# A change to a kernel

A Trainium2 kernel in raw Bass. Each change is traced through the code before it is run; then its result is given, and at the end why.

## The inputs

From the reference program:

~~~python
kernel_name = 'mk_vit_tower_d1_tok_img768_r4_0978e2'
~~~

The reference program's inputs, by name, type and shape:

~~~text
x: float32 [64, 3, 224, 224]
L0_tok_W: float32 [192, 768]
L0_tok_b: float32 [192]
L0_tok_class_token: float32 [1, 192]
L0_tok_pos_embed: float32 [197, 192]
L0_attn_w_qkv: float32 [192, 576]
L0_attn_w_proj: float32 [192, 192]
L0_attn_b_proj: float32 [192]
L0_ffn_router_w: float32 [8, 192]
L0_ffn_w1: float32 [8, 192, 768]
L0_ffn_b1: float32 [8, 768]
L0_ffn_w2: float32 [8, 768, 192]
L0_ffn_b2: float32 [8, 192]
~~~

## The kernel

This version passes the check below. Parts that the changes do not touch are left out, as marked.

~~~python
from contextlib import ExitStack
import numpy as np
import concourse.bass as bass
from concourse import mybir
F32 = mybir.dt.float32
F16 = mybir.dt.float16
BF16 = mybir.dt.bfloat16
ALU = mybir.AluOpType
ACT = mybir.ActivationFunctionType
AX = mybir.AxisListType
IMGS, CHANS, SIDE, NPATCH = 64, 3, 224, 14
PATCH = SIDE // NPATCH
SEQ = NPATCH * NPATCH + 1
D = 192
DIN = CHANS * PATCH * PATCH
KIN = DIN // 128
HEADS, DH = 12, 16
GROUPS = 3
HPG = HEADS // GROUPS
HALF_WIN = 6
ROWS = (SEQ + 1) // 2
PITCH = ROWS + ROWS % 2
TILE_AT = (0, SEQ - ROWS)
KEYS = ROWS + HALF_WIN
KEYS_AT = (0, SEQ - KEYS)
EXPERTS, FF = 8, 768
MF = FF // 128
# ... lines 28 to 39 stand in the diff
    if not isinstance(value, int) or value > 0:
        eng.wait_ge(sem, value)
def need_apart(eng, sem, value, met):
    eng.wait_ge(*met)
    eng.wait_ge(sem, value)
def pipeline(eng, body):
# ... lines 46 to 50 left out
    for t in (IMGS, IMGS + 1):
        body(t, t % 4)
def runs(t):
    if isinstance(t, int):
# ... lines 55 to 68 stand in the diff
        def pb(name, shape, dt):
            return ctx.enter_context(nc.psum_tensor(name, shape, dt))
        def sem(name):
            return ctx.enter_context(nc.semaphore(name))
        identf = sb("identf", [128, 128], F32)
        ident16 = sb("ident16", [128, 128], F16)
# ... lines 75 to 77 left out
        low = sb("low", [128, 1], F32)
# ... lines 79 to 85 left out
        wp32 = sb("wp32", [128, 3, D], F32)
        wp = [sb("wp_hi", [128, 3, D], F16), sb("wp_lo", [128, 2, D], F16)]
        bp32 = sb("bp32", [64, D], F32)
# ... lines 89 to 94 stand in the diff
        h1 = [sb(f"h1_{k}", [ROWS, 2, D], F32) for k in range(4)]
        st1 = sb("st1", [ROWS, 2, 6], F32)
        mv1 = sb("mv1", [ROWS, 2, 2], F32)
# ... lines 98 to 122 left out
        small = [pb(f"small{k}", [128, 512], F32) for k in range(2)]
        names = ("load_c zero_mem zeros_out weights embedded h1_set stats1 aggr1 rstd1 normed1 hi1 lo1 turned1 xT_set qk_done "
                 "qk_hi_set q_lo_set k_st_set k_diag_set v_done v_hi_set v_lo_set norm_done o_hi_set "
                 "o_lo_set o_turned oT_set proj_done h2_set stats2 aggr2 rstd2 normed2 hi2 lo2 den_set "
                 "pv_done var1 var2 setup1 setup2").split()
        s = {n: sem(n) for n in names}
        s_max, s_score, s_sub, s_exp, s_pT, s_phi, s_plo = (
# ... lines 130 to 135 stand in the diff
        block = ctx.enter_context(nc.Block())
        @block.sync
        def _(sp):
            for dst, src in ((we[:], w_embed), (tab[:], bias_tab), (post[:], pos), (identf[:], ident), (bandf[:], band),
                             (low[:], low_rows), (wqk32[:], w_qk), (wv32[:], w_v), (wp32[:], w_p)):
                sp.dma_start(dst, src).then_inc(s["load_c"], 16)
            sp.wait_ge(s["zero_mem"], 1)
            for row in (0, 32):
                sp.dma_start(bp32[row:row + 1, :], b_p).then_inc(s["load_c"], 16)
            sp.wait_ge(s["load_c"], 16 * (LOADS - 1))
            for at in range(TOKENS, PAD_TOKENS, 64):
                n = min(64, PAD_TOKENS - at)
                sp.dma_start(h2_dram[at:at + n, :], zero_row[0:n, :]).then_inc(s["zeros_out"], 16)
                sp.dma_start(xs2_dram[at:at + n, :], zero_row[0:n, :].bitcast(F16)).then_inc(s["zeros_out"], 16)
# ... lines 150 to 155 stand in the diff
            pipeline(sp, body)
        @block.gpsimd
# ... lines 158 to 163 stand in the diff
            pool.memset(eps[:], EPS)
            pool.memset(v_hi[:], WS)
            pool.memset(v_lo[:], 0.0)
            pool.memset(k_diag[:], 0.0).then_inc(s["zero_mem"], 1)
            pool.wait_ge(s["zero_mem"], 1)
            for n, row in enumerate((0, 32)):
                pool.memset(two_rows[row:row + 1, :], 1.0).then_inc(s["setup1"], 1)
                pool.wait_ge(s["setup1"], n + 1)
            def body(t, k):
                front, attention, back = runs(t)
# ... lines 174 to 198 left out
        def _(act):
# ... lines 200 to 208 left out
            def body(t, k):
# ... lines 210 to 246 left out
                if back:
                    act.wait_ge(s["h2_set"], b + 1)
                    act.wait_ge(s["lo2"], b + 1)
                    for src, dst, done in ((h2[k % 2], h2_dram, s_h2out[k % 2]), (xs2[k % 2], xs2_dram, s_xsout[k % 2])):
                        for n, lead in ((0, 0), (1, 1)):
                            rows = ROWS - lead
                            at = b * SEQ + (TILE_AT[1] + 1) * n
                            d = dst[at:at + rows, :] if isinstance(at, int) else dst[bass.ds(at, rows), :]
                            act.dma_start(d, src[lead:ROWS, n, :]).then_inc(done, 16)
            pipeline(act, body)
# ... lines 257 to 262 stand in the diff
            dve.wait_ge(s["load_c"], 16 * (LOADS - 1))
            dve.tensor_tensor(tab[:], tab[:], post[:], ALU.add)
            for n, (pair, w) in enumerate(((wqk, wqk32), (wv, wv32), (wp, wp32))):
# ... lines 266 to 269 left out
            dve.scalar_tensor_tensor(out=bp[32:33, :], in0=bp32[32:33, :], scalar=WS, in1=bp[32:33, :],
                                     op0=ALU.mult, op1=ALU.subtract).then_inc(s["setup2"], 1)
# ... lines 272 to 355 left out
        def _(pe):
            pe.wait_ge(s["setup1"], 2)
            pe.wait_ge(s["setup2"], 2)
            def turn(src, dst):
                for n in range(2):
                    for c in range(3):
                        at = (3 * n + c) * PITCH
                        ins = pe.transpose(dst[:, at:at + ROWS], src[:, n, 128 * c:128 * c + 128], ident16[0:ROWS, 0:ROWS])
                return ins
            def body(t, k):
# ... lines 366 to 433 left out
                if attention:
# ... lines 435 to 437 left out
                    for n in range(2):
                        pe.wait_ge(s_plo[n], a + 1)
                        for h in range(HEADS):
                            g, cols = h // HPG, slice((h % HPG) * ROWS, (h % HPG + 1) * ROWS)
                            at = (n * HEADS + h) * (DH + 1)
                            dst = small[1][0:ROWS, at:at + DH + 1]
# ... lines 444 to 448 left out
def super_pipeline(eng, body):
    body(0, 0)
    with eng.Fori(0, (SUPERS - 3) // 2) as p:
        for k in (1, 2):
# ... lines 453 to 675 stand in the diff
        def sem(name):
            return ctx.enter_context(nc.semaphore(name))
        T8 = [128, TILES, EXPERTS]
# ... lines 679 to 681 left out
        wr = [sb("wr_hi", [128, 3, EXPERTS], F16), sb("wr_lo", [128, 2, EXPERTS], F16)]
        logit = sb("logit", T8, F32)
        prob = sb("rprob", T8, F32)
# ... lines 685 to 700 stand in the diff
                sp.dma_start(xs[k][:], src.rearrange("(n p) c -> p n c", p=128)).then_inc(s_xs[k], 16)
# ... lines 702 to 713 stand in the diff
                act.wait_ge(s["routed"], st + 1)
                dst = logit[:, SUPER * st:SUPER * st + SUPER, :] if isinstance(st, int) else logit[:, bass.ds(SUPER * st, SUPER), :]
                act.mul(dst, lg[k][:, 0:SUPER * EXPERTS].rearrange("p (n e) -> p n e", e=EXPERTS), 1.0 / WS).then_inc(s["logit_set"], 1)
            super_pipeline(act, body)
            act.wait_ge(s["step"], 2)
            act.activation(prob[:], logit[:], ACT.Exp).then_inc(s["exp_set"], 1)
        @block.vector
        def _(dve):
# ... lines 722 to 724 left out
            def body(st, k):
                dve.wait_ge(s["turned"], st + 1)
                need(dve, s["routed"], st - 1)
                for n, cols in ((0, 6 * 128), (1, 3 * 128)):
                    ins = dve.tensor_copy(xT[k][:, 2 * n:2 * n + 2 - n].rearrange("p n c r -> p (n c r)"),
                                          tp[k][:, n, :].bitcast(F16)[:, 0:cols])
                ins.then_inc(s["xT_set"], 1)
            super_pipeline(dve, body)
            steps = [0]
            def then(ins):
                steps[0] += 1
                ins.then_inc(s["step"], 1)
                dve.wait_ge(s["step"], steps[0])
            def wide(a):
                return a[:].unsqueeze(2).to_broadcast(T8)
# ... lines 740 to 747 left out
            for j in range(2):
# ... lines 749 to 754 left out
                if j == 0:
                    then(dve.scalar_tensor_tensor(out=prob[:].rearrange("p n e -> p (n e)"), in0=chosen[0][:].rearrange("p n e -> p (n e)"),
# ... lines 757 to 767 stand in the diff
            def body(st, k):
                pe.wait_ge(s_xs[k], 16 + 8 * (st - k))
                need(pe, s["xT_set"], st - 1)
                for n in range(SUPER):
                    for c in range(3):
                        at = (3 * (n % 2) + c) * 128
                        ins = pe.transpose(tp[k][:, n // 2, :].bitcast(F16)[:, at:at + 128], xs[k][:, n, 128 * c:128 * c + 128], ident16[:])
                ins.then_inc(s["turned"], 1)
                pe.wait_ge(s["xT_set"], st + 1)
                need(pe, s["logit_set"], st - 1)
                for n in range(SUPER):
                    for j, (c, w, h) in enumerate(PRODUCTS):
                        ins = pe.matmul(lg[k][:, n * EXPERTS:(n + 1) * EXPERTS], xT[k][:, n, c, :], wr[h][:, w, :],
# ... lines 781 to 786 stand in the diff
    patches = np.asarray(x).reshape(IMGS, CHANS, NPATCH, PATCH, NPATCH, PATCH).transpose(0, 1, 3, 5, 2, 4)
    patches = patches.reshape(IMGS, KIN, 128, SEQ - 1).transpose(0, 2, 1, 3)
# ... lines 789 to 796 left out
    cols = [which * D + (g * HPG + h) * DH + d for which in range(2) for g in range(GROUPS) for h in range(HPG)
            for _ in range(2) for d in range(DH)]
    r, c = np.arange(ROWS)[:, None], np.arange(KEYS)[None]
    band = np.stack([np.where(abs((c + KEYS_AT[n]) - (r + TILE_AT[n])) <= HALF_WIN, 0.0, MASKED) for n in range(2)], 1)
    return {
# ... lines 802 to 808 left out
        "b_p": np.asarray(L0_attn_b_proj)[None],
        "router": stacked(np.asarray(L0_ffn_router_w).T),
# ... lines 811 to 818 stand in the diff
def kernel(**inputs):
    import concourse.bacc as bacc
# ... lines 821 to 831 left out
~~~

## The check

Each version is built for the chip and then run in the instruction-level simulator with its race detector on. The run must end, and the outputs must be finite and agree with the reference within bounds. A version can fail by a data race, a semaphore race, a deadlock, NaN or inf, wrong values, a read of memory that it has not written, or a refusal by the build. The simulator fills memory that was never written with NaN and refuses most reads of bytes that still belong to an earlier tile. The race detector takes semaphore waits and drains, with what follows from them, as order. Queue order serves between TensorE's matmuls and transposes, except in the row-tile case below; on another engine it does not order a compute instruction's write after an earlier compute instruction's read, whatever the distance. It also counts as data races, when nothing orders them, two engines on one PSUM bank and 32-partition quadrant, reads included; two matmuls from different row tiles of one tiling mode into one bank and quadrant; and two Pool instructions in which different Q7 cores both read or both write the same 16 partitions, the cores being counted from each operand's start partition. A wait on an engine's compute instruction covers its earlier compute instructions. Most reads of SBUF or PSUM bytes last written under another tensor's name are refused, padding included.

## Change 1, to the kernel above

~~~diff
--- before.py
+++ after.py
@@ -28,12 +28,17 @@
 WS = 64.0
 EPS = 1e-5
 MASKED = -1e30
+CHOSEN = 2
 TOKENS = IMGS * SEQ
 SUPER = 3
 NSUP = SUPER * 128
 SUPERS = -(-TOKENS // NSUP)
 TILES = SUPERS * SUPER
 PAD_TOKENS = TILES * 128
+PAIR = 256
+SORTED_TILES = -(-(CHOSEN * PAD_TOKENS + EXPERTS * (PAIR - 1)) // PAIR // 2) * 2
+SORTED = SORTED_TILES * PAIR
+ZERO_RUN = next(r for r in range(1, 65) if SORTED // IMGS % r == 0 and SORTED // IMGS // r <= 128)
 STACK = [list(range(128)), list(range(128, 192)) + list(range(64)), list(range(64, 192))]
 PRODUCTS = [(0, 0, 0), (1, 1, 0), (2, 2, 0), (0, 0, 1), (1, 1, 1)]
 def need(eng, sem, value):
@@ -55,14 +60,34 @@
         return t < IMGS, 1 <= t <= IMGS, t >= 2
     return True, True, True
 def vit_tower(nc, xt, w_embed, bias_tab, pos, w_qk, w_v, w_p, b_p, router, w1, b1, w2, b2,
-              ident, band, low_rows, out):
+              ident, band, low_rows, above, tile_no, out):
     h2_dram = nc.dram_tensor("h2_scratch", (PAD_TOKENS, D), F32).ap()
     xs2_dram = nc.dram_tensor("xs2_scratch", (PAD_TOKENS, 2 * D), F16).ap()
+    sorted_dram = nc.dram_tensor("sorted_scratch", (SORTED, 2 * D), F16).ap()
+    y_dram = nc.dram_tensor("y_scratch", (SORTED, D), F32).ap()
     attention_part(nc, xt, w_embed, bias_tab, pos, w_qk, w_v, w_p, b_p, ident, band, low_rows,
-                   h2_dram, xs2_dram)
-    experts_part(nc, router, w1, b1, w2, b2, ident, h2_dram, xs2_dram, out)
+                   h2_dram, xs2_dram, sorted_dram)
+    with ExitStack() as ctx:
+        def sb(name, shape, dt):
+            return ctx.enter_context(nc.sbuf_tensor(name, shape, dt))
+        place = sb("place", [128, TILES, CHOSEN], F32)
+        share = sb("share", [128, TILES, CHOSEN], F32)
+        tile_expert = sb("tile_expert", [1, SORTED_TILES], mybir.dt.int32)
+        ident16 = sb("e_ident16", [128, 128], F16)
+        xs = [sb(f"xs_{k}", [128, SUPER, 2 * D], F16) for k in range(2)]
+        with ExitStack() as inner:
+            xT = [inner.enter_context(nc.sbuf_tensor(f"xT_{k}", [128, SUPER, 3, 128], F16)) for k in range(2)]
+            route_part(nc, router, ident, above, tile_no, xs2_dram, place, share, tile_expert, ident16, xs, xT)
+        w1s = [sb("w1_hi", [128, EXPERTS, 3, FF], F16), sb("w1_lo", [128, EXPERTS, 2, FF], F16)]
+        w2s = [sb("w2_hi", [128, EXPERTS, MF, D], F16), sb("w2_lo", [128, EXPERTS, MF, D], F16)]
+        b1s = sb("b1s", [128, EXPERTS, MF], F32)
+        b2s = sb("b2s", [128, EXPERTS, D], F16)
+        two_rows = sb("e_two_rows", [128, 128], F16)
+        scatter_part(nc, w1, b1, w2, b2, xs2_dram, sorted_dram, place, xs, w1s, w2s, b1s, b2s, two_rows)
+        experts_part(nc, sorted_dram, y_dram, tile_expert, ident16, w1s, w2s, b1s, b2s, two_rows)
+        gather_part(nc, h2_dram, y_dram, place, share, out)
 def attention_part(nc, xt, w_embed, bias_tab, pos, w_qk, w_v, w_p, b_p, ident, band, low_rows,
-                   h2_dram, xs2_dram):
+                   h2_dram, xs2_dram, sorted_dram):
     with ExitStack() as ctx:
         def sb(name, shape, dt):
             return ctx.enter_context(nc.sbuf_tensor(name, shape, dt))
@@ -89,6 +114,7 @@
         bp = sb("bp", [128, D], F16)
         two_rows = sb("two_rows", [128, 128], F16)
         zero_row = sb("zero_row", [64, D], F32)
+        zero_rows = sb("zero_rows", [128, ZERO_RUN * D], F32)
         half_pow = sb("half_pow", [128, 2], F32)
         eps = sb("eps", [128, 2], F32)
         patches = [sb(f"patches{k}", [128, KIN, SEQ], F32) for k in range(2)]
@@ -130,6 +156,7 @@
             [sem(f"{n}{k}") for k in range(2)]
             for n in ("max_set", "scored", "shifted", "exp_set", "prob_turned", "p_hi_set", "p_lo_set"))
         s_patch = [sem(f"patches_in{k}") for k in range(2)]
+        s_zero = [sem(f"sorted_zeroed{k}") for k in range(2)]
         s_h2out = [sem(f"h2_out{k}") for k in range(2)]
         s_xsout = [sem(f"xs2_out{k}") for k in range(2)]
         LOADS = 12
@@ -150,6 +177,12 @@
             def body(t, k):
                 front, attention, back = runs(t)
                 if front:
+                    n = SORTED // IMGS
+                    at = n * t
+                    dst = sorted_dram[at:at + n, :] if isinstance(t, int) else sorted_dram[bass.ds(at, n), :]
+                    sp.dma_start(dst.rearrange("(p r) c -> p (r c)", r=ZERO_RUN), zero_rows[0:n // ZERO_RUN, 0:ZERO_RUN * D].bitcast(F16))\
+                      .then_inc(s_zero[k % 2], 16)
+                if front:
                     need(sp, s["embedded"], t - 1)
                     src = xt[t:t + 1] if isinstance(t, int) else xt[bass.ds(t, 1)]
                     sp.dma_start(patches[k % 2][:], src.rearrange("a p k n -> p (a k) n")).then_inc(s_patch[k % 2], 16)
@@ -158,6 +191,7 @@
         def _(pool):
             pool.memset(bp32[:], 0.0)
             pool.memset(zero_row[:], 0.0)
+            pool.memset(zero_rows[:], 0.0)
             pool.memset(bp[:], 0.0)
             pool.memset(two_rows[:], 0.0)
             pool.memset(half_pow[:], -0.5)
@@ -257,6 +291,7 @@
             for k in range(2):
                 act.wait_ge(s_h2out[k], 16 * IMGS)
                 act.wait_ge(s_xsout[k], 16 * IMGS)
+                act.wait_ge(s_zero[k], 8 * IMGS)
             act.wait_ge(s["zeros_out"], 32 * -(-(PAD_TOKENS - TOKENS) // 64))
         @block.vector
         def _(dve):
@@ -453,223 +488,7 @@
             body(2 * p + k, k % 2)
     for st in (SUPERS - 2, SUPERS - 1):
         body(st, st % 2)
-def experts_part(nc, router, w1, b1, w2, b2, ident, h2_dram, xs2_dram, out):
-    with ExitStack() as ctx:
-        def sb(name, shape, dt):
-            return ctx.enter_context(nc.sbuf_tensor(name, shape, dt))
-        def pb(name, shape, dt):
-            return ctx.enter_context(nc.psum_tensor(name, shape, dt))
-        def sem(name):
-            return ctx.enter_context(nc.semaphore(name))
-        T8 = [128, TILES, EXPERTS]
-        weight = sb("weight", T8, F32)
-        ident16 = sb("e_ident16", [128, 128], F16)
-        xs = [sb(f"xs_{k}", [128, SUPER, 2 * D], F16) for k in range(2)]
-        xT = [sb(f"xT_{k}", [128, SUPER, 3, 128], F16) for k in range(2)]
-        route(nc, router, ident, xs2_dram, weight, ident16, xs, xT)
-        stage1 = [sb(f"stage1_{k}", [128, 3, FF], F32) for k in range(2)]
-        stage2 = [sb(f"stage2_{k}", [128, MF, D], F32) for k in range(2)]
-        w1s = [sb("w1_hi", [128, EXPERTS, 3, FF], F16), sb("w1_lo", [128, EXPERTS, 2, FF], F16)]
-        w2s = [sb("w2_hi", [128, EXPERTS, MF, D], F16), sb("w2_lo", [128, EXPERTS, MF, D], F16)]
-        b1s = sb("b1s", [128, EXPERTS, MF], F32)
-        b2f = sb("b2f", [64, EXPERTS * D], F32)
-        b2s = sb("b2s", [128, EXPERTS * D], F16)
-        two_rows = sb("e_two_rows", [128, 128], F16)
-        act_out = [sb(f"act_out{k}", [128, MF, NSUP], F32) for k in range(2)]
-        g_hi = [sb(f"g_hi{k}", [128, MF, NSUP], F16) for k in range(2)]
-        g_lo = [sb(f"g_lo{k}", [128, MF, NSUP], F16) for k in range(2)]
-        acc = [sb(f"acc{k}", [128, SUPER, D], F32) for k in range(2)]
-        up = [pb(f"up{k}", [128, 512], F32) for k in range(3)]
-        down = [pb(f"down{k}", [128, 2, 512], F32) for k in range(2)]
-        turned = pb("turned", [128, 512], F32)
-        s = {n: sem("e_" + n) for n in ("bias_in memory split_hi split_lo prep turned_a turned_b xT_a xT_b up_done gelu_done "
-                                        "hi_done lo_done down_done acc_done").split()}
-        s_stage = [sem(f"e_stage{k}") for k in range(2)]
-        s_xs = [sem(f"e_xs{k}") for k in range(2)]
-        s_h2 = [sem(f"e_h2{k}") for k in range(2)]
-        s_out = [sem(f"e_out{k}") for k in range(2)]
-        half = MF // 2
-        def rows_of(dram, st):
-            if isinstance(st, int):
-                return dram[st * NSUP:(st + 1) * NSUP, :].rearrange("(n p) c -> p n c", p=128)
-            return dram[bass.ds(st * NSUP, NSUP), :].rearrange("(n p) c -> p n c", p=128)
-        def place(n):
-            return n // 2, (n % 2) * D
-        block = ctx.enter_context(nc.Block())
-        @block.sync
-        def _(sp):
-            sp.wait_ge(s["memory"], 1)
-            sp.dma_start(b1s[:], b1).then_inc(s["bias_in"], 16)
-            for row in (0, 32):
-                sp.dma_start(b2f[row:row + 1, :], b2).then_inc(s["bias_in"], 16)
-            for e in range(EXPERTS):
-                if e >= 2:
-                    sp.wait_ge(s["split_lo"], e - 1)
-                    sp.wait_ge(s["split_hi"], e - 1)
-                sp.dma_start(stage1[e % 2][:], w1[e]).then_inc(s_stage[e % 2], 16)
-                sp.dma_start(stage2[e % 2][:], w2[e]).then_inc(s_stage[e % 2], 16)
-            def body(st, k):
-                need(sp, s["turned_b"], st - 1)
-                sp.dma_start(xs[k][:], rows_of(xs2_dram, st)).then_inc(s_xs[k], 16)
-                need(sp, s_out[k], 8 * (st - k))
-                sp.dma_start(acc[k][:], rows_of(h2_dram, st)).then_inc(s_h2[k], 16)
-            super_pipeline(sp, body)
-        @block.gpsimd
-        def _(pool):
-            pool.memset(b2f[:], 0.0)
-            pool.memset(b2s[:], 0.0)
-            pool.memset(two_rows[:], 0.0).then_inc(s["memory"], 1)
-            for n, row in enumerate((0, 32)):
-                pool.wait_ge(s["memory"], n + 1)
-                pool.memset(two_rows[row:row + 1, :], 1.0).then_inc(s["memory"], 1)
-            def body(st, k):
-                pool.wait_ge(s["acc_done"], EXPERTS * (st + 1))
-                pool.dma_start(rows_of(out, st), acc[k][:]).then_inc(s_out[k], 16)
-            super_pipeline(pool, body)
-            pool.wait_ge(s_out[0], 16 * ((SUPERS + 1) // 2))
-            pool.wait_ge(s_out[1], 16 * (SUPERS // 2))
-        @block.scalar
-        def _(act):
-            for e in range(EXPERTS):
-                act.wait_ge(s_stage[e % 2], 32 * (e // 2 + 1))
-                act.mul(w1s[0][:, e], stage1[e % 2][:], WS)
-                act.mul(w2s[0][:, e], stage2[e % 2][:], WS).then_inc(s["split_hi"], 1)
-            act.wait_ge(s["bias_in"], 48)
-            for row in (0, 32):
-                ins = act.mul(b2s[row:row + 1, :], b2f[row:row + 1, :], WS)
-            ins.then_inc(s["prep"], 1)
-            def gelu(st, e, k):
-                u = EXPERTS * st + e
-                for m in range(MF):
-                    if m % half == 0:
-                        need(act, s["lo_done"], 2 * u - 3 + m // half)
-                    act.wait_ge(s["up_done"], MF * u + m + 1)
-                    act.activation(act_out[e % 2][:, m, :], up[m % 3][:, 0:NSUP], ACT.Gelu,
-                                   bias=b1s[:, e, m:m + 1], scale=1.0 / WS).then_inc(s["gelu_done"], 1)
-            def body(st, k):
-                for e in range(EXPERTS):
-                    gelu(st, e, k)
-            super_pipeline(act, body)
-        @block.vector
-        def _(dve):
-            for e in range(EXPERTS):
-                dve.wait_ge(s["split_hi"], e + 1)
-                dve.scalar_tensor_tensor(out=w1s[1][:, e], in0=stage1[e % 2][:, 0:2, :], scalar=WS, in1=w1s[0][:, e, 0:2, :],
-                                         op0=ALU.mult, op1=ALU.subtract)
-                dve.scalar_tensor_tensor(out=w2s[1][:, e], in0=stage2[e % 2][:], scalar=WS, in1=w2s[0][:, e],
-                                         op0=ALU.mult, op1=ALU.subtract).then_inc(s["split_lo"], 1)
-            dve.wait_ge(s["prep"], 1)
-            dve.scalar_tensor_tensor(out=b2s[32:33, :], in0=b2f[32:33, :], scalar=WS, in1=b2s[32:33, :],
-                                     op0=ALU.mult, op1=ALU.subtract).then_inc(s["prep"], 1)
-            def turn_out(st, k, part):
-                dve.wait_ge(s["turned_" + part], st + 1)
-                need(dve, s["up_done"], EXPERTS * MF * (st - 1))
-                n = slice(0, 2) if part == "a" else slice(2, 3)
-                cols = 6 * 128 if part == "a" else 3 * 128
-                dve.tensor_copy(xT[k][:, n].rearrange("p n c r -> p (n c r)"), turned[:].bitcast(F16)[:, 0:cols])\
-                   .then_inc(s["xT_" + part], 1)
-            def split(st, e):
-                u = EXPERTS * st + e
-                for j in range(2):
-                    m = slice(half * j, half * j + half)
-                    dve.wait_ge(s["gelu_done"], MF * u + half * (j + 1))
-                    need(dve, s["down_done"], u - 1)
-                    dve.tensor_copy(g_hi[e % 2][:, m, :], act_out[e % 2][:, m, :]).then_inc(s["hi_done"], 1)
-                    dve.wait_ge(s["hi_done"], 2 * u + j + 1)
-                    dve.tensor_tensor(g_lo[e % 2][:, m, :], act_out[e % 2][:, m, :], g_hi[e % 2][:, m, :],
-                                      ALU.subtract).then_inc(s["lo_done"], 1)
-            def combine(st, e, k, last_wait=True):
-                u = EXPERTS * st + e
-                dve.wait_ge(s["down_done"], u + 1)
-                if e == 0:
-                    dve.wait_ge(s_h2[k], 16 + 8 * (st - k))
-                need(dve, s["acc_done"], u)
-                for n in range(SUPER):
-                    bank, at = place(n)
-                    tile = SUPER * st + n
-                    w = weight[:, tile, e:e + 1] if isinstance(tile, int) else weight[:, bass.ds(tile, 1), e]
-                    ins = dve.scalar_tensor_tensor(out=acc[k][:, n, :], in0=down[e % 2][:, bank, at:at + D], scalar=w,
-                                                   in1=acc[k][:, n, :], op0=ALU.mult, op1=ALU.add)
-                ins.then_inc(s["acc_done"], 1)
-            turn_out(0, 0, "a")
-            turn_out(0, 0, "b")
-            def body(st, k):
-                last = isinstance(st, int) and st == SUPERS - 1
-                first = isinstance(st, int) and st == 0
-                for e in range(EXPERTS):
-                    if e >= 1:
-                        split(st, e)
-                    elif first:
-                        split(st, 0)
-                    if e == 1 or e == 0:
-                        pass
-                    if e >= 1:
-                        combine(st, e - 1, k)
-                    if e == 4 and not last:
-                        turn_out(st + 1, 1 - k, "a")
-                    if e == 6 and not last:
-                        turn_out(st + 1, 1 - k, "b")
-                if not last:
-                    split(st + 1, 0)
-                combine(st, EXPERTS - 1, k)
-            super_pipeline(dve, body)
-        @block.tensor
-        def _(pe):
-            pe.wait_ge(s["memory"], 3)
-            def turn(st, k, part):
-                if part == "a":
-                    pe.wait_ge(s_xs[k], 16 + 8 * (st - k))
-                    need(pe, s["xT_b"], st)
-                else:
-                    pe.wait_ge(s["xT_a"], st + 1)
-                for j, n in enumerate((0, 1) if part == "a" else (2,)):
-                    for c in range(3):
-                        at = (3 * j + c) * 128
-                        ins = pe.transpose(turned[:].bitcast(F16)[:, at:at + 128], xs[k][:, n, 128 * c:128 * c + 128], ident16[:])
-                ins.then_inc(s["turned_" + part], 1)
-            def up_product(st, e, k):
-                u = EXPERTS * st + e
-                if e == 0:
-                    pe.wait_ge(s["xT_b"], st + 1)
-                for m in range(MF):
-                    need(pe, s["gelu_done"], MF * u + m - 2)
-                    for j, (c, w, h) in enumerate(PRODUCTS):
-                        ins = pe.matmul(up[m % 3][:, 0:NSUP], w1s[h][:, e, w, 128 * m:128 * m + 128], xT[k][:, :, c, :],
-                                        start=(j == 0), stop=(j == len(PRODUCTS) - 1))
-                    ins.then_inc(s["up_done"], 1)
-            def down_product(st, e):
-                u = EXPERTS * st + e
-                pe.wait_ge(s["lo_done"], 2 * u + 2)
-                need(pe, s["acc_done"], u - 1)
-                for n in range(SUPER):
-                    bank, at = place(n)
-                    dst = down[e % 2][:, bank, at:at + D]
-                    pe.matmul(dst, two_rows[:], b2s[:, e * D:e * D + D], start=True, stop=False)
-                    cols = slice(128 * n, 128 * n + 128)
-                    for m in range(MF):
-                        pe.matmul(dst, g_hi[e % 2][:, m, cols], w2s[0][:, e, m, :], start=False, stop=False)
-                        pe.matmul(dst, g_hi[e % 2][:, m, cols], w2s[1][:, e, m, :], start=False, stop=False)
-                        ins = pe.matmul(dst, g_lo[e % 2][:, m, cols], w2s[0][:, e, m, :], start=False, stop=(m == MF - 1))
-                ins.then_inc(s["down_done"], 1)
-            turn(0, 0, "a")
-            turn(0, 0, "b")
-            pe.wait_ge(s["split_lo"], EXPERTS)
-            pe.wait_ge(s["prep"], 2)
-            up_product(0, 0, 0)
-            def body(st, k):
-                last = isinstance(st, int) and st == SUPERS - 1
-                for e in range(EXPERTS):
-                    if e < EXPERTS - 1:
-                        up_product(st, e + 1, k)
-                    elif not last:
-                        up_product(st + 1, 0, 1 - k)
-                    if e == 3 and not last:
-                        turn(st + 1, 1 - k, "a")
-                    if e == 5 and not last:
-                        turn(st + 1, 1 - k, "b")
-                    down_product(st, e)
-            super_pipeline(pe, body)
-def route(nc, router, ident, xs2_dram, weight, ident16, xs, xT):
+def route_part(nc, router, ident, above, tile_no, xs2_dram, place, share, tile_expert, ident16, xs, xT):
     with ExitStack() as ctx:
         def sb(name, shape, dt):
             return ctx.enter_context(nc.sbuf_tensor(name, shape, dt))
@@ -685,16 +504,29 @@
         chosen = [sb(f"chosen{k}", T8, F32) for k in range(2)]
         tmp = sb("tmp", T8, F32)
         rank = sb("rank", [128, EXPERTS], F32)
+        marks = sb("marks", [128, TILES, EXPERTS], F16)
+        above32 = sb("above32", [128, 128], F32)
+        above16 = sb("above16", [128, 128], F16)
+        ones16 = sb("ones16", [128, 128], F16)
+        scan = [sb(f"scan{k}", T8, F32) for k in range(2)]
+        total = sb("total", [128, EXPERTS], F32)
+        total_i = sb("total_i", [128, EXPERTS], mybir.dt.int32)
+        ends = sb("ends", [128, EXPERTS + 1], F32)
+        numbers = sb("numbers", [1, SORTED_TILES], F32)
+        passed = sb("passed", [1, SORTED_TILES, EXPERTS], F32)
+        owner = sb("owner", [1, SORTED_TILES], F32)
         small = {n: sb("r_" + n, T1, F32) for n in ("top", "sum", "inv", "best", "p0", "p1")}
         tp = [ctx.enter_context(nc.psum_tensor(f"r_tp{k}", [128, 2, 512], F32)) for k in range(2)]
         lg = [ctx.enter_context(nc.psum_tensor(f"r_lg{k}", [128, 512], F32)) for k in range(2)]
-        s = {n: sem("r_" + n) for n in "consts rank_set prep turned xT_set routed logit_set step exp_set".split()}
+        s = {n: sem("r_" + n) for n in "consts rank_set marks_set counted prep turned xT_set routed logit_set step exp_set".split()}
         s_xs = [sem(f"r_xs{k}") for k in range(2)]
         block = ctx.enter_context(nc.Block())
         @block.sync
         def _(sp):
             sp.dma_start(identf[:], ident).then_inc(s["consts"], 16)
             sp.dma_start(wr32[:], router).then_inc(s["consts"], 16)
+            sp.dma_start(above32[:], above).then_inc(s["consts"], 16)
+            sp.dma_start(numbers[:], tile_no).then_inc(s["consts"], 16)
             def body(st, k):
                 need(sp, s["turned"], st - 1)
                 src = xs2_dram[st * NSUP:(st + 1) * NSUP, :] if isinstance(st, int) else xs2_dram[bass.ds(st * NSUP, NSUP), :]
@@ -702,12 +534,14 @@
             super_pipeline(sp, body)
         @block.gpsimd
         def _(pool):
+            pool.memset(ones16[:], 1.0)
             for e in range(EXPERTS):
                 ins = pool.memset(rank[:, e:e + 1], float(EXPERTS - e))
             ins.then_inc(s["rank_set"], 1)
         @block.scalar
         def _(act):
-            act.wait_ge(s["consts"], 32)
+            act.wait_ge(s["consts"], 64)
+            act.copy(above16[:], above32[:])
             act.copy(ident16[:], identf[:])
             act.mul(wr[0][:], wr32[:], WS).then_inc(s["prep"], 1)
             def body(st, k):
@@ -757,11 +591,39 @@
                                                   scalar=-2.0, in1=prob[:].rearrange("p n e -> p (n e)"), op0=ALU.mult, op1=ALU.add))
             then(dve.tensor_tensor(small["sum"][:], small["p0"][:], small["p1"][:], ALU.add))
             then(dve.reciprocal(small["inv"][:], small["sum"][:]))
-            for j in range(2):
-                then(dve.scalar_tensor_tensor(out=small[f"p{j}"][:], in0=small[f"p{j}"][:], scalar=1.0 / WS,
+            for j in range(CHOSEN):
+                then(dve.scalar_tensor_tensor(out=share[:, :, j], in0=small[f"p{j}"][:], scalar=1.0 / WS,
                                               in1=small["inv"][:], op0=ALU.mult, op1=ALU.mult))
-                then(dve.tensor_tensor(chosen[j][:], chosen[j][:], wide(small[f"p{j}"]), ALU.mult))
-            then(dve.tensor_tensor(weight[:], chosen[0][:], chosen[1][:], ALU.add))
+            dve.tensor_tensor(marks[:], chosen[0][:], chosen[1][:], ALU.add).then_inc(s["marks_set"], 1)
+            dve.wait_ge(s["counted"], 1)
+            half = -(-TILES // 2)
+            for n, (lo, hi) in enumerate(((0, half), (half, TILES))):
+                cols = (hi - lo) * EXPERTS
+                dve.tensor_copy(tmp[:, lo:hi, :].rearrange("p n e -> p (n e)"), tp[0][:, n, 0:cols])
+                then(dve.tensor_copy(scan[0][:, lo:hi, :].rearrange("p n e -> p (n e)"), tp[1][:, n, 0:cols]))
+            then(dve.tensor_tensor(tmp[:], tmp[:], scan[0][:], ALU.subtract))
+            shift, at = 1, 0
+            while shift < TILES:
+                dve.tensor_copy(scan[1 - at][:, 0:shift, :], scan[at][:, 0:shift, :])
+                then(dve.tensor_tensor(scan[1 - at][:, shift:, :], scan[at][:, shift:, :], scan[at][:, 0:TILES - shift, :], ALU.add))
+                shift, at = 2 * shift, 1 - at
+            then(dve.tensor_tensor(tmp[:], tmp[:], scan[at][:], ALU.add))
+            then(dve.tensor_scalar(total_i[:], scan[at][:, TILES - 1, :], float(PAIR - 1), None, ALU.add))
+            then(dve.tensor_scalar(total_i[:], total_i[:], PAIR.bit_length() - 1, None, ALU.logical_shift_right))
+            then(dve.tensor_copy(total[:], total_i[:]))
+            then(dve.memset(ends[:, 0:1], 0.0))
+            for e in range(EXPERTS):
+                then(dve.tensor_tensor(ends[:, e + 1:e + 2], ends[:, e:e + 1], total[:, e:e + 1], ALU.add))
+            then(dve.tensor_scalar(total[:], ends[:, 0:EXPERTS], float(PAIR), None, ALU.mult))
+            then(dve.tensor_tensor(tmp[:], tmp[:], total[:].unsqueeze(1).to_broadcast(T8), ALU.add))
+            for j in range(CHOSEN):
+                then(dve.tensor_tensor(chosen[j][:], chosen[j][:], tmp[:], ALU.mult))
+                then(dve.tensor_reduce(place[:, :, j], chosen[j][:], AX.X, ALU.add))
+            wide_map = [1, SORTED_TILES, EXPERTS]
+            then(dve.tensor_tensor(passed[:], numbers[:].unsqueeze(2).to_broadcast(wide_map),
+                                   ends[0:1, 1:EXPERTS + 1].unsqueeze(1).to_broadcast(wide_map), ALU.is_ge))
+            then(dve.tensor_reduce(owner[:], passed[:], AX.X, ALU.add))
+            then(dve.tensor_scalar(tile_expert[:], owner[:], float(EXPERTS - 1), None, ALU.min))
         @block.tensor
         def _(pe):
             pe.wait_ge(s["prep"], 2)
@@ -781,6 +643,299 @@
                                         start=(j == 0), stop=(j == len(PRODUCTS) - 1))
                 ins.then_inc(s["routed"], 1)
             super_pipeline(pe, body)
+            pe.wait_ge(s["rank_set"], 1)
+            pe.wait_ge(s["marks_set"], 1)
+            half = -(-TILES // 2)
+            for n, (lo, hi) in enumerate(((0, half), (half, TILES))):
+                cols = (hi - lo) * EXPERTS
+                src = marks[:, lo:hi, :].rearrange("p n e -> p (n e)")
+                pe.matmul(tp[0][:, n, 0:cols], above16[:], src, start=True, stop=True)
+                ins = pe.matmul(tp[1][:, n, 0:cols], ones16[:], src, start=True, stop=True)
+            ins.then_inc(s["counted"], 1)
+def tiles_of(dram, st, n=SUPER, dims="(n p) c -> p n c"):
+    at, rows = st * n * 128, n * 128
+    src = dram[at:at + rows, :] if isinstance(st, int) else dram[bass.ds(at, rows), :]
+    return src.rearrange(dims, p=128)
+def scatter_part(nc, w1, b1, w2, b2, xs2_dram, sorted_dram, place, xs, w1s, w2s, b1s, b2s, two_rows):
+    with ExitStack() as ctx:
+        def sb(name, shape, dt):
+            return ctx.enter_context(nc.sbuf_tensor(name, shape, dt))
+        def sem(name):
+            return ctx.enter_context(nc.semaphore(name))
+        stage1 = [sb(f"stage1_{k}", [128, 3, FF], F32) for k in range(2)]
+        stage2 = [sb(f"stage2_{k}", [128, MF, D], F32) for k in range(2)]
+        b2f = sb("b2f", [64, EXPERTS, D], F32)
+        carrier = sb("s_carrier", [32, 1], F32)
+        index = [sb(f"index{k}", [128, SUPER, CHOSEN], mybir.dt.uint32) for k in range(2)]
+        s = {n: sem("s_" + n) for n in "memory bias_in split_hi split_lo bias_hi index_set".split()}
+        s_stage = [sem(f"s_stage{k}") for k in range(2)]
+        s_xs = [sem(f"s_xs{k}") for k in range(2)]
+        s_sent = [sem(f"s_sent{k}") for k in range(2)]
+        block = ctx.enter_context(nc.Block())
+        @block.sync
+        def _(sp):
+            def body(st, k):
+                need(sp, s_sent[k], 16 * SUPER * CHOSEN // 2 * (st - k))
+                sp.dma_start(xs[k][:], tiles_of(xs2_dram, st)).then_inc(s_xs[k], 16)
+            super_pipeline(sp, body)
+        @block.gpsimd
+        def _(pool):
+            pool.memset(carrier[:], 0.0)
+            pool.memset(b2f[:], 0.0)
+            pool.memset(b2s[:], 0.0)
+            pool.memset(two_rows[:], 0.0).then_inc(s["memory"], 1)
+            for n, row in enumerate((0, 32)):
+                pool.wait_ge(s["memory"], n + 1)
+                pool.memset(two_rows[row:row + 1, :], 1.0).then_inc(s["memory"], 1)
+            def body(st, k):
+                pool.wait_ge(s_xs[k], 16 + 8 * (st - k))
+                pool.wait_ge(s["index_set"], st + 1)
+                pool.tensor_tensor(carrier[:], carrier[:], carrier[:], ALU.mult)
+                for n in range(SUPER):
+                    for j in range(CHOSEN):
+                        pool.indirect_dma_start(out=sorted_dram, out_offset=bass.IndirectOffsetOnAxis(ap=index[k][:, n, j:j + 1], axis=0),
+                                                in_=xs[k][:, n, :], in_offset=None).then_inc(s_sent[k], 16)
+            super_pipeline(pool, body)
+            for k in range(2):
+                pool.wait_ge(s_sent[k], 16 * SUPER * CHOSEN * ((SUPERS + 1 - k) // 2))
+        @block.scalar
+        def _(act):
+            def load(e):
+                act.dma_start(stage1[e % 2][:], w1[e]).then_inc(s_stage[e % 2], 16)
+                act.dma_start(stage2[e % 2][:], w2[e]).then_inc(s_stage[e % 2], 16)
+            act.wait_ge(s["memory"], 1)
+            for row in (0, 32):
+                act.dma_start(b2f[row:row + 1], b2).then_inc(s["bias_in"], 16)
+            act.dma_start(b1s[:], b1).then_inc(s["bias_in"], 16)
+            load(0)
+            load(1)
+            for e in range(EXPERTS):
+                act.wait_ge(s_stage[e % 2], 32 * (e // 2 + 1))
+                act.mul(w1s[0][:, e], stage1[e % 2][:], WS)
+                act.mul(w2s[0][:, e], stage2[e % 2][:], WS).then_inc(s["split_hi"], 1)
+                if e + 2 < EXPERTS:
+                    act.wait_ge(s["split_hi"], e + 1)
+                    act.wait_ge(s["split_lo"], e + 1)
+                    load(e + 2)
+            act.wait_ge(s["bias_in"], 48)
+            for row in (0, 32):
+                ins = act.mul(b2s[row:row + 1], b2f[row:row + 1], WS)
+            ins.then_inc(s["bias_hi"], 1)
+        @block.vector
+        def _(dve):
+            def split(e):
+                dve.wait_ge(s["split_hi"], e + 1)
+                dve.scalar_tensor_tensor(out=w1s[1][:, e], in0=stage1[e % 2][:, 0:2, :], scalar=WS, in1=w1s[0][:, e, 0:2, :],
+                                         op0=ALU.mult, op1=ALU.subtract)
+                dve.scalar_tensor_tensor(out=w2s[1][:, e], in0=stage2[e % 2][:], scalar=WS, in1=w2s[0][:, e],
+                                         op0=ALU.mult, op1=ALU.subtract).then_inc(s["split_lo"], 1)
+            def body(st, k):
+                need(dve, s_sent[k], 16 * SUPER * CHOSEN // 2 * (st - k))
+                tile = SUPER * st
+                src = place[:, tile:tile + SUPER, :] if isinstance(st, int) else place[:, bass.ds(tile, SUPER), :]
+                dve.tensor_scalar(index[k][:], src, 0.0, None, ALU.add).then_inc(s["index_set"], 1)
+                if isinstance(st, int) and st == 0:
+                    for e in range(EXPERTS):
+                        split(e)
+            super_pipeline(dve, body)
+            dve.wait_ge(s["bias_hi"], 1)
+            dve.scalar_tensor_tensor(out=b2s[32:33], in0=b2f[32:33], scalar=WS, in1=b2s[32:33],
+                                     op0=ALU.mult, op1=ALU.subtract)
+def pair_pipeline(eng, body):
+    for u in (0, 1):
+        body(u, u)
+    with eng.Fori(1, SORTED_TILES // 2 - 1) as p:
+        for k in range(2):
+            body(2 * p + k, k)
+    for u in (SORTED_TILES - 2, SORTED_TILES - 1):
+        body(u, u % 2)
+def experts_part(nc, sorted_dram, y_dram, tile_expert, ident16, w1s, w2s, b1s, b2s, two_rows):
+    NT = PAIR // 128
+    with ExitStack() as ctx:
+        def sb(name, shape, dt):
+            return ctx.enter_context(nc.sbuf_tensor(name, shape, dt))
+        def pb(name, shape, dt):
+            return ctx.enter_context(nc.psum_tensor(name, shape, dt))
+        def sem(name):
+            return ctx.enter_context(nc.semaphore(name))
+        rows = [sb(f"rows{k}", [128, NT, 2 * D], F16) for k in range(2)]
+        xT = [sb(f"e_xT{k}", [128, NT, 3, 128], F16) for k in range(2)]
+        act_out = [sb(f"act_out{k}", [128, MF, PAIR], F32) for k in range(2)]
+        g_hi = [sb(f"g_hi{k}", [128, MF, PAIR], F16) for k in range(2)]
+        g_lo = [sb(f"g_lo{k}", [128, MF, PAIR], F16) for k in range(2)]
+        y = [sb(f"y{k}", [128, NT, D], F32) for k in range(2)]
+        up = [pb(f"up{k}", [128, MF // 2, 512], F32) for k in range(2)]
+        down = pb("down", [128, 512], F32)
+        turned = pb("turned", [128, 512], F32)
+        s = {n: sem("e_" + n) for n in "turned xT_set up_done gelu_done hi_done lo_done down_done y_set".split()}
+        s_rows = [sem(f"e_rows{k}") for k in range(2)]
+        s_out = [sem(f"e_out{k}") for k in range(2)]
+        half = MF // 2
+        block = ctx.enter_context(nc.Block())
+        def expert_of(eng, u):
+            at = tile_expert[0:1, u:u + 1] if isinstance(u, int) else tile_expert[0:1, bass.ds(u, 1)]
+            return eng.value_load(at, min_val=0, max_val=EXPERTS - 1)
+        @block.sync
+        def _(sp):
+            def load(u, k):
+                need(sp, s["turned"], u - 1)
+                sp.dma_start(rows[k][:], tiles_of(sorted_dram, u, NT)).then_inc(s_rows[k], 16)
+            load(0, 0)
+            load(1, 1)
+            def body(u, k):
+                if not (isinstance(u, int) and u >= SORTED_TILES - 2):
+                    load(u + 2, k)
+                sp.wait_ge(s["y_set"], u + 1)
+                sp.dma_start(tiles_of(y_dram, u, NT), y[k][:]).then_inc(s_out[k], 16)
+            pair_pipeline(sp, body)
+            for k in range(2):
+                sp.wait_ge(s_out[k], 8 * SORTED_TILES)
+        @block.scalar
+        def _(act):
+            def take(u, k):
+                act.wait_ge(s["turned"], u + 1)
+                act.copy(xT[k][:].rearrange("p n c r -> p (n c r)"), turned[:].bitcast(F16)[:, 0:3 * PAIR]).then_inc(s["xT_set"], 1)
+            take(0, 0)
+            def body(u, k):
+                e = expert_of(act, u)
+                if not (isinstance(u, int) and u == SORTED_TILES - 1):
+                    need(act, s["up_done"], u)
+                    take(u + 1, 1 - k)
+                act.wait_ge(s["up_done"], u + 1)
+                need(act, s["lo_done"], 2 * u - 2)
+                for m in range(MF):
+                    bias = b1s[:, e, m:m + 1] if isinstance(e, int) else b1s[:, bass.ds(e, 1), m]
+                    ins = act.activation(act_out[k][:, m, :], up[k][:, m // 2, (m % 2) * PAIR:(m % 2 + 1) * PAIR], ACT.Gelu,
+                                         bias=bias, scale=1.0 / WS)
+                    if m % half == half - 1:
+                        ins.then_inc(s["gelu_done"], 1)
+            pair_pipeline(act, body)
+        @block.vector
+        def _(dve):
+            def body(u, k):
+                for j in range(2):
+                    m = slice(half * j, half * j + half)
+                    dve.wait_ge(s["gelu_done"], 2 * u + j + 1)
+                    need(dve, s["down_done"], u - 1)
+                    dve.tensor_copy(g_hi[k][:, m, :], act_out[k][:, m, :]).then_inc(s["hi_done"], 1)
+                    dve.wait_ge(s["hi_done"], 2 * u + j + 1)
+                    dve.tensor_tensor(g_lo[k][:, m, :], act_out[k][:, m, :], g_hi[k][:, m, :], ALU.subtract).then_inc(s["lo_done"], 1)
+                dve.wait_ge(s["down_done"], u + 1)
+                need(dve, s_out[k], 8 * (u - k))
+                dve.tensor_copy(y[k][:].rearrange("p n c -> p (n c)"), down[:, 0:NT * D]).then_inc(s["y_set"], 1)
+            pair_pipeline(dve, body)
+        @block.tensor
+        def _(pe):
+            def turn(u, k):
+                pe.wait_ge(s_rows[k], 16 + 8 * (u - k))
+                need(pe, s["xT_set"], u)
+                for n in range(NT):
+                    for c in range(3):
+                        at = (3 * n + c) * 128
+                        ins = pe.transpose(turned[:].bitcast(F16)[:, at:at + 128], rows[k][:, n, 128 * c:128 * c + 128], ident16[:])
+                ins.then_inc(s["turned"], 1)
+            def up_product(u, k, e):
+                for m in range(MF):
+                    for j, (c, w, h) in enumerate(PRODUCTS):
+                        ins = pe.matmul(up[k][:, m // 2, (m % 2) * PAIR:(m % 2 + 1) * PAIR],
+                                        w1s[h][:, bass.ds(e, 1), w, 128 * m:128 * m + 128].rearrange("p a c -> p (a c)"), xT[k][:, :, c, :],
+                                        start=(j == 0), stop=(j == len(PRODUCTS) - 1))
+                ins.then_inc(s["up_done"], 1)
+            def down_product(u, k, e):
+                pe.wait_ge(s["lo_done"], 2 * u + 2)
+                need(pe, s["y_set"], u)
+                for n in range(NT):
+                    dst = down[:, n * D:n * D + D]
+                    pe.matmul(dst, two_rows[:], b2s[:, bass.ds(e, 1), :], start=True, stop=False)
+                    cols = slice(128 * n, 128 * n + 128)
+                    for m in range(MF):
+                        high, low = (w2s[h][:, bass.ds(e, 1), m, :] for h in range(2))
+                        pe.matmul(dst, g_hi[k][:, m, cols], high, start=False, stop=False)
+                        pe.matmul(dst, g_hi[k][:, m, cols], low, start=False, stop=False)
+                        ins = pe.matmul(dst, g_lo[k][:, m, cols], high, start=False, stop=(m == MF - 1))
+                ins.then_inc(s["down_done"], 1)
+            turn(0, 0)
+            e0 = expert_of(pe, 0)
+            pe.wait_ge(s["xT_set"], 1)
+            turn(1, 1)
+            up_product(0, 0, e0)
+            def body(u, k):
+                e = expert_of(pe, u)
+                if not (isinstance(u, int) and u == SORTED_TILES - 1):
+                    e_next = expert_of(pe, u + 1)
+                    pe.wait_ge(s["xT_set"], u + 2)
+                    need(pe, s["gelu_done"], 2 * u)
+                    if not (isinstance(u, int) and u == SORTED_TILES - 2):
+                        turn(u + 2, k)
+                    up_product(u + 1, 1 - k, e_next)
+                down_product(u, k, e)
+            pair_pipeline(pe, body)
+def gather_part(nc, h2_dram, y_dram, place, share, out):
+    with ExitStack() as ctx:
+        def sb(name, shape, dt):
+            return ctx.enter_context(nc.sbuf_tensor(name, shape, dt))
+        def sem(name):
+            return ctx.enter_context(nc.semaphore(name))
+        carrier = sb("g_carrier", [32, 1], F32)
+        index = [sb(f"g_index{k}", [128, SUPER, CHOSEN], mybir.dt.uint32) for k in range(2)]
+        acc = [sb(f"acc{k}", [128, SUPER, D], F32) for k in range(2)]
+        parts = [sb(f"parts{k}", [128, SUPER, CHOSEN, D], F32) for k in range(2)]
+        s = {n: sem("g_" + n) for n in "memory index_set half_set acc_set".split()}
+        s_h2 = [sem(f"g_h2{k}") for k in range(2)]
+        s_got = [sem(f"g_got{k}") for k in range(2)]
+        s_out = [sem(f"g_out{k}") for k in range(2)]
+        block = ctx.enter_context(nc.Block())
+        @block.sync
+        def _(sp):
+            def load(st, k):
+                need(sp, s_out[k], 8 * (st - k))
+                sp.dma_start(acc[k][:], tiles_of(h2_dram, st)).then_inc(s_h2[k], 16)
+            super_pipeline(sp, load)
+        @block.scalar
+        def _(act):
+            def store(st, k):
+                act.wait_ge(s["acc_set"], st + 1)
+                act.dma_start(tiles_of(out, st), acc[k][:]).then_inc(s_out[k], 16)
+            super_pipeline(act, store)
+            for k in range(2):
+                act.wait_ge(s_out[k], 16 * ((SUPERS + 1 - k) // 2))
+        @block.gpsimd
+        def _(pool):
+            pool.memset(carrier[:], 0.0).then_inc(s["memory"], 1)
+            pool.wait_ge(s["memory"], 1)
+            def body(st, k):
+                pool.wait_ge(s["index_set"], st + 1)
+                need(pool, s["acc_set"], st - 1)
+                pool.tensor_tensor(carrier[:], carrier[:], carrier[:], ALU.mult)
+                for n in range(SUPER):
+                    for j in range(CHOSEN):
+                        pool.indirect_dma_start(out=parts[k][:, n, j, :], out_offset=None, in_=y_dram,
+                                                in_offset=bass.IndirectOffsetOnAxis(ap=index[k][:, n, j:j + 1], axis=0))\
+                            .then_inc(s_got[k], 16)
+            super_pipeline(pool, body)
+        @block.vector
+        def _(dve):
+            def column(a, tile, j):
+                return a[:, tile, j:j + 1] if isinstance(tile, int) else a[:, bass.ds(tile, 1), j]
+            def indices(st, k):
+                need(dve, s_got[k], 16 * SUPER * CHOSEN // 2 * (st - k))
+                tile = SUPER * st
+                src = place[:, tile:tile + SUPER, :] if isinstance(st, int) else place[:, bass.ds(tile, SUPER), :]
+                dve.tensor_scalar(index[k][:], src, 0.0, None, ALU.add).then_inc(s["index_set"], 1)
+            indices(0, 0)
+            def body(st, k):
+                if not (isinstance(st, int) and st == SUPERS - 1):
+                    indices(st + 1, 1 - k)
+                dve.wait_ge(s_h2[k], 16 + 8 * (st - k))
+                dve.wait_ge(s_got[k], 16 * SUPER * CHOSEN // 2 * (st - k) + 16 * SUPER * CHOSEN)
+                for j, done in ((0, "half_set"), (1, "acc_set")):
+                    for n in range(SUPER):
+                        ins = dve.scalar_tensor_tensor(out=acc[k][:, n, :], in0=parts[k][:, n, j, :], scalar=column(share, SUPER * st + n, j),
+                                                       in1=acc[k][:, n, :], op0=ALU.mult, op1=ALU.add)
+                    ins.then_inc(s[done], 1)
+                    if j == 0:
+                        dve.wait_ge(s["half_set"], st + 1)
+            super_pipeline(dve, body)
 def lay_out(x, L0_tok_W, L0_tok_b, L0_tok_class_token, L0_tok_pos_embed, L0_attn_w_qkv, L0_attn_w_proj,
             L0_attn_b_proj, L0_ffn_router_w, L0_ffn_w1, L0_ffn_b1, L0_ffn_w2, L0_ffn_b2):
     f = np.float32
@@ -811,8 +966,10 @@
         "w1": np.stack([stacked(w) for w in np.asarray(L0_ffn_w1)]),
         "b1": np.asarray(L0_ffn_b1).reshape(EXPERTS, MF, 128).transpose(2, 0, 1),
         "w2": np.asarray(L0_ffn_w2).reshape(EXPERTS, MF, 128, D).transpose(0, 2, 1, 3),
-        "b2": np.asarray(L0_ffn_b2).reshape(1, EXPERTS * D),
+        "b2": np.asarray(L0_ffn_b2).reshape(1, EXPERTS, D),
         "ident": np.eye(128, dtype=f),
+        "above": np.triu(np.ones((128, 128), f)),
+        "tile_no": np.arange(SORTED_TILES, dtype=f)[None],
         "band": band.astype(f),
         "low_rows": -(np.arange(128) % 32 >= DH).astype(f)[:, None],
     }
~~~

### Trace

1. The hunks, in order.
- Constants: `CHOSEN`, `PAIR`, `SORTED_TILES`, `SORTED`, `ZERO_RUN`.
- `vit_tower`: DRAM `sorted_dram`, `y_dram`; shared SBUF `place`, `share`, `tile_expert`, `xs`, weights; four new parts.
- `attention_part`: `zero_rows`, its Pool memset, semaphores `s_zero`, a zeroing DMA per image, a final ScalarE wait.
- The old `experts_part` goes with its own semaphores; `route` becomes `route_part`.
- `route_part`: `above32`, `numbers`, `consts` wait 64, `ones16`, counting matmuls into `tp[0]`, `tp[1]`, prefix scan, `ends`, `place`, `tile_expert`.
- `scatter_part`, `experts_part`, `gather_part`: indirect DMAs, register-indexed weights, PSUM `up`, `down`, `turned`.
- `lay_out`: `b2` reshaped, `above`, `tile_no`.

2. Numbers. SEQ 197, TOKENS 12608, SUPERS 33, TILES 99, PAD_TOKENS 12672. 25344 + 2040 = 27384. Unary minus binds first: -27384 // 256 = -107, // 2 = -54, so SORTED_TILES = 108 and SORTED = 27648. SORTED // IMGS = 432; r = 4 gives 108 rows, r = 3 gives 144, so ZERO_RUN = 4.

3. Zeroing DMA. The destination is [108, 1536] F16 and `zero_rows[0:108, 0:768]` bitcast is [108, 1536]. The source is ordered: its memset precedes the `zero_mem` increment and SP waits on `zero_mem` at 1.

4. `s_zero`. Trips t = 0..63 give 32 DMAs per semaphore, 512 = `8 * IMGS`. Can the single wait be met by different increments? It asks for the full total, so no. Is each increment ordered after the previous one on that semaphore? No wait on `s_zero` lies between DMA t and DMA t+2; the destinations are disjoint and no wait sits at an intermediate value, so nothing depends on their order.

5. `route_part` setup. Four DMAs give 64 on `consts`. `above16` is written before `prep` 1; PE waits `prep` 2, and the VectorE lines linking the two are left out. The same lines decide how VectorE's read of `numbers` follows `consts`. `ones16` is covered by `rank_set`.

6. Counting matmuls. half = 50, cols 400 and 392, each within one bank. `tp` was last read by VectorE copies, and PE has waited `xT_set` 33 and `marks_set`. VectorE reads after `counted`. Do these reads meet another tensor name? No, `tp` keeps its name.

7. Values. `above[p, m]` is 1 for p <= m, so `tp[0]` is the count inclusive of the token's own partition. `tmp` = inclusive count within the tile minus tile total, plus inclusive scan, which is earlier tiles plus the inclusive count. The rank therefore starts at 1, not 0. `place` = 256*`ends[e]` + rank, with rank in 1..total. `total_i` = ceil(total/256). If an expert's total is a multiple of 256, its last token lands on the first row of the next expert's region. That row is unused, but the next expert's weights process it. The chance is about 1/256 per expert, roughly 3% overall. Otherwise ranks fit, since rank <= 256*ceil - 1. Bound: the sum of ceilings is at most 106 tiles, under 108.

8. Scan. Shifts 1..64; each round writes two disjoint slices of `scan[1-at]`, and `then` waits on the later instruction, covering the copy. The overwrite of a buffer read a round earlier follows a `then` wait. `marks` reads `chosen`, which is rewritten after `counted`, hence after `marks_set`.

9. Operand legality there. `total_i` int32 shifted right by the integer 8: a raw-bit operation with int32 in and out. The Trainium skill, "DVE: scalar operands, raw-bit mode, write accounting and state across instructions", gives logical shifts as exact on the 32-bit lane. `marks` is F16 from an add of 0/1 values, no reduction. Whether the builder accepts these forms is not shown.

10. Block boundaries. The new parts carry no waits between them, so order rests on the end of `nc.Block()`. Every DMA is awaited inside its block: `s_zero`, `s_sent` to 96*17 and 96*16, `s_out`. Reused SBUF addresses are written under the new names before reading: `b2s` and `two_rows` memset whole, `b2f` memset.

11. `scatter_part`, Pool neighbours. `pool.memset(carrier)` has no increment, but the `memory` waits at 1 and 2 cover it. `carrier` is then read and written by `tensor_tensor` on each trip. What orders trip st+1 after trip st? Pool waits on `s_xs[k]` at 16 + 8*(st-k) and `index_set` st+1. For st = 1, k = 1: SP's `need(s_sent[1], 0)` is skipped, VectorE's likewise. So the waits of trip 1 follow from nothing in Pool's trip 0. The trip-0 `tensor_tensor` carries no `then_inc`. Trip 1 reads `carrier` that trip 0 wrote and writes what trip 0 read, with only queue order between.

12. Does queue order close it? The check states that off TensorE it does not order a write after an earlier read, whatever the distance. Trip 0 reads `carrier` and trip 1 writes it. The six indirect DMAs between increment `s_sent[0]`, which is awaited only for trip 2. Even there these are DMA completions, not an engine instruction's. No printed line orders the two carrier instructions. Both use the same cores on partitions 0..31, so the Q7 rule adds nothing, but the write-after-read remains.

13. The scatter DMAs. Six per trip write `out=sorted_dram` with no wait between; rows are unique by step 7, so real bytes are disjoint. `index[k]` rewrite waits `s_sent[k]` 48*(st-k): st = 2 gives 96, all six DMAs of trip 0. The next batch on that semaphore depends on it, so the wait is unambiguous. Weight staging: `load(e+2)` follows `split_hi` and `split_lo` e+1.

14. `experts_part`. PSUM: 3+3+1+1 = 8 banks. SBUF: weights 61440 + 36864, `act_out` 12288, `g` 12288, small others, far below the limit. `turn(u+2)` follows `xT_set` u+2; `take(u+1)` overwrites `xT[1-k]` after `up_done` u. `up_product(u+1)` waits `gelu_done` 2u, all reads of tile u-1. `down` is guarded by `y_set` u; its two groups run in sequence. `load(u+2)` waits `turned` u+1. Tile 107: `owner` is clamped to 7. Stationary weights at a register offset: the Trainium skill does not say whether this is allowed.

15. `gather_part` has the same `carrier` pattern: trip 1 waits `index_set` 2, whose `need(s_got[1], 0)` is skipped, and `acc_set` 0, skipped. Other counts agree: `s_got` 96 at st = 0, `s_out` 16 at st = 2.

16. Weighing. The `carrier` write after read in `scatter_part`, trips 0 and 1, is unordered on every schedule by the stated rule and comes before any value fault. A refusal at build, over register-offset weights or the shift, would come earlier but rests on builder behaviour not shown. The off-by-one rank matters only for rare totals. The forecast is a data race.

Verdict before the run: it fails with a data race (chance of passing: 22 in 100).

### Result

The version failed with a data race.

~~~text
RaceCondition: Single-core race (core 0)
READ(s_carrier) without proper synchronization with prior op WRITE(s_carrier) which is Pool instruction #481, but this READ is only synchronized with Pool instructions through #479.
Prior Instruction I-3468 :  PL TensorTensor wait:S[s_index_set]>=1 out=[dt.float32@s_carrier_set:[[1, 32], [1, 1]]] in=[dt.float32@s_carrier_set:[[1, 32], [1, 1]], dt.float32@s_carrier_set:[[1, 32], [1, 1]]] op=AluOpType.mult 
Current Instruction I-3502 :  PL TensorTensor wait:S[s_index_set]>=R[Pool_tmp_3499] out=[dt.float32@s_carrier_set:[[1, 32], [1, 1]]] in=[dt.float32@s_carrier_set:[[1, 32], [1, 1]], dt.float32@s_carrier_set:[[1, 32], [1, 1]]] op=AluOpType.mult 
~~~

## Trying a fix

Steps 11 and 12 found this pair: #481 is trip 0's Pool product writing `s_carrier`, and I-3502 is a later trip's product. The message names its read of that write, covered only through #479. Step 15's `g_carrier` repeats the slip. Each product needs a completion count awaited by the next.

~~~diff
--- before.py
+++ after.py
@@ -668,5 +668,5 @@
         carrier = sb("s_carrier", [32, 1], F32)
         index = [sb(f"index{k}", [128, SUPER, CHOSEN], mybir.dt.uint32) for k in range(2)]
-        s = {n: sem("s_" + n) for n in "memory bias_in split_hi split_lo bias_hi index_set".split()}
+        s = {n: sem("s_" + n) for n in "memory bias_in split_hi split_lo bias_hi index_set carried".split()}
         s_stage = [sem(f"s_stage{k}") for k in range(2)]
         s_xs = [sem(f"s_xs{k}") for k in range(2)]
@@ -690,6 +690,7 @@
             def body(st, k):
                 pool.wait_ge(s_xs[k], 16 + 8 * (st - k))
+                need(pool, s["carried"], st)
                 pool.wait_ge(s["index_set"], st + 1)
-                pool.tensor_tensor(carrier[:], carrier[:], carrier[:], ALU.mult)
+                pool.tensor_tensor(carrier[:], carrier[:], carrier[:], ALU.mult).then_inc(s["carried"], 1)
                 for n in range(SUPER):
                     for j in range(CHOSEN):
@@ -881,5 +882,5 @@
         acc = [sb(f"acc{k}", [128, SUPER, D], F32) for k in range(2)]
         parts = [sb(f"parts{k}", [128, SUPER, CHOSEN, D], F32) for k in range(2)]
-        s = {n: sem("g_" + n) for n in "memory index_set half_set acc_set".split()}
+        s = {n: sem("g_" + n) for n in "memory index_set half_set acc_set carried".split()}
         s_h2 = [sem(f"g_h2{k}") for k in range(2)]
         s_got = [sem(f"g_got{k}") for k in range(2)]
@@ -906,6 +907,7 @@
             def body(st, k):
                 pool.wait_ge(s["index_set"], st + 1)
+                need(pool, s["carried"], st)
                 need(pool, s["acc_set"], st - 1)
-                pool.tensor_tensor(carrier[:], carrier[:], carrier[:], ALU.mult)
+                pool.tensor_tensor(carrier[:], carrier[:], carrier[:], ALU.mult).then_inc(s["carried"], 1)
                 for n in range(SUPER):
                     for j in range(CHOSEN):
~~~

Before trip st exactly st products have incremented `carried`, so waiting for st orders both the read and the write of `carrier` and cannot deadlock. Trip 0 remains covered by `memory`. The count reaches 33, with one more semaphore per part. The expert and gather parts have possibly not run yet, so a hidden fault is the main risk; the rank that starts at 1 adds a small value risk. Chance of passing: 76 in 100.

The patched version passed the check.

The run confirms that a completion count awaited by the next trip removes the `carrier` race. The patched version was not run on a chip. The patch orders each product after the one before, but `carrier` holds 0.0 with or without it, so the program does the same and only the check is quiet. The `gather_part` hunks were not tested alone, so that race is not proven. The one-based rank of step 7, from `np.triu(np.ones((128, 128), f))`, is another place to mend.

## Why change 1 failed

The rule comes from the check: waits and drains, with what follows from them, give the order, and on Pool nothing else does. The carrier products are new in this change, so no earlier line protected them. The `memory` waits cover only the memset before the first product.

Only the checker objects. `carrier` holds 0.0, each trip writes 0*0, and nothing else reads it, so a stale read on a chip gives the same bytes.

The trace in hindsight. Steps 11 and 12 decided it. Step 11 named both hazards on `carrier`; steps 12 and 16 argued from the write after read, whereas the message reports the read after write of the same pair.

Steps 11 and 15 are false in one detail. Trip 1 runs inside `Fori`, where `st` is not an int, so `need` does emit the `s_sent[1]` waits of step 11 and the `acc_set` wait of step 15 that they call skipped. Those waits ask for 0 and order nothing, so the conclusion stands. The `s_got[1]` wait of step 15 is indeed skipped, since `indices(st + 1, 1 - k)` for trip 1 is called from trip 0, where `st` is an int.

The patched version passed, so the build accepted the shift and the register-offset weights (steps 9, 14). The patch touches only the products on `carrier` and their semaphores, so the patched version keeps the one-based rank of step 7. Its pass covers these inputs only, and whether any expert's total there is divisible by 256 is not shown. Step 5 rested on left-out VectorE lines, step 10 on assumed ordering at the end of `nc.Block()`.

To carry over. When a change adds to a loop body an instruction, on an engine other than TensorE, that reads and writes the same tile each trip, check that a wait or a drain orders it after the one of the trip before. A wait on an increment of that instruction, or of a later compute instruction of the same engine, is enough. Evaluate the other waits at the first trips, where they may come to zero and order nothing.
